# A change to a kernel

A Trainium2 kernel in raw Bass. Each change is traced through the code before it is run; then its result is given, and at the end why.

## The inputs

From the reference program:

~~~python
kernel_name = 'mk_gnn_ffn_d1_gnn_r8_1ee2d4'
~~~

The reference program's inputs, by name, type and shape:

~~~text
x: float32 [1250, 512]
src: int32 [41250]
dst: int32 [41250]
L0_gnn_wc: float32 [512, 512]
L0_gnn_wn: float32 [512, 512]
L0_gnn_bias: float32 [512]
L0_ffn_Wr: float32 [512, 8]
L0_ffn_br: float32 [8]
L0_ffn_W1: float32 [8, 512, 512]
L0_ffn_b1: float32 [8, 512]
L0_ffn_W2: float32 [8, 512, 512]
L0_ffn_b2: float32 [8, 512]
~~~

## The kernel

This version passes the check below. Parts that the changes do not touch are left out, as marked.

~~~python
import numpy as np
import concourse.bass as bass
from concourse import mybir
from contextlib import ExitStack
P = 128
H = 512
KC = H // P
N = 1250
E_EDGES = 41250
NEXP = 8
NT = -(-N // P)
LAST = N - (NT - 1) * P
NS = NT * P
# ... lines 14 to 21 left out
WC = WIN * SB
# ... lines 23 to 25 left out
ROW = H + 2
TOKT = (N - NEXP) // P + NEXP
SLOTS = TOKT * P
PAD_SRC, PAD_DST = 16384, 8192
N_PAD_EDGES = ETP * P - E_EDGES
EPS = 1e-5
# ... lines 32 to 39 stand in the diff
ACT_TILES_0 = [r for r in range(TPC) if r % 8]
BASE = [P * r // TPC - MARGIN for r in range(TPC)]
# ... lines 42 to 56 left out
T_TRI = T_ID + P
T_IOTA = T_TRI + P
# ... lines 59 to 65 stand in the diff
T_WIDE = HB * P
def tables():
    t = np.zeros((P, T_COLS + T_WIDE), np.float32)
    p = np.arange(P)
    t[:, T_ID:T_ID + P] = np.eye(P)
    t[:, T_TRI:T_TRI + P] = p[:, None] < p[None, :]
    t[:, T_IOTA:T_IOTA + WC] = np.arange(WC)
# ... lines 73 to 81 stand in the diff
    t[:, T_DIFF:T_DIFF + P] = d
    t[:, T_TRI8:T_COLS] = np.tril(np.ones((NEXP, NEXP)), -1).reshape(-1)
    t[:, T_COLS:] = np.arange(T_WIDE)
    return t
def wait_for(eng, sem, n):
    if not isinstance(n, int) or n > 0:
        eng.wait_ge(sem, n)
# ... lines 89 to 98 stand in the diff
    ALU, ACT, AX = mybir.AluOpType, mybir.ActivationFunctionType, mybir.AxisListType.X
    beta_rows = nc.dram_tensor("beta_rows", (NS, H), f32, kind="Internal").ap()
    node_rows = nc.dram_tensor("node_rows", (NS, ROW), f32, kind="Internal").ap()
    ctx = ExitStack()
    with ctx:
        def sb(name, shape, dt):
            return ctx.enter_context(nc.sbuf_tensor(name, shape, dt))
        def pb(name, shape, dt=f32):
            return ctx.enter_context(nc.psum_tensor(name, shape, dt))
        def sem(name):
# ... lines 109 to 118 left out
        with nc.sbuf_tensor("adj", [P, NT, NS], f16) as adj:
            with nc.sbuf_tensor("w_graph", [P, 2, KC, H], f32) as w_graph:
                pass
            with nc.sbuf_tensor("lhs", [P, 2, NT, P], f32r) as lhs:
                pass
        wn_sb, wc_sb = w_graph[:, 0, :, :], w_graph[:, 1, :, :]
        mid = sb("mid", [P, NT * NS // 2 + 2 * KC * H], f32)
        rows = mid[:, 0:TOKT * ROW].rearrange("p (j c) -> p j c", j=TOKT)
# ... lines 127 to 132 left out
        gather_at = mid[:, g0 + ETP:g0 + 2 * ETP].bitcast(i32)
        xrow = sb("xrow", [P, NT * ROW], f32)
        X = xrow[:, :].rearrange("p (i c) -> p i c", i=NT)
        xT = sb("xT", [P, KC * P], f32)
        y_out = xrow[:, 0:H]
        b2_b = xrow[:, NT * ROW - NEXP * H:]
        hid = sb("hid", [P, H], f32)[:, :]
        xn = sb("xn", [P, H], f32)
        bias_b = sb("bias_b", [P, H], f32)
# ... lines 142 to 148 stand in the diff
        not_top = tabs[:, T_PLACE:T_PLACE + NT * NEXP].rearrange("p (i e) -> p i e", i=NT)
        tri8 = tabs[:, T_TRI8:T_COLS].rearrange("p (e f) -> p e f", e=NEXP)
        padding = tabs[:, T_PAD:T_PAD + NT]
        diff = sb("diff", [P, P], f16)
        trib = sb("trib", [P, P], bf16)
        onesb = sb("onesb", [P, P], bf16)
        onesf = sb("onesf", [P, P], f32)
        iota16 = sb("iota16", [P, WC], f16)
        r0 = W1_LATE * KC * H
        raw = w1_sb[:, r0:r0 + 2 * 3 * P].bitcast(i32).rearrange("p (a c) -> p a c", a=2)
        rawf = w1_sb[:, r0 + 6 * P:r0 + 12 * P].rearrange("p (a c) -> p a c", a=2)
        lane = w1_sb[:, r0 + 12 * P:r0 + 12 * P + ETP].bitcast(i32)
        block_i = w1_sb[:, r0 + 16 * P:r0 + 16 * P + ETP].bitcast(i32)
        missed = w1_sb[:, r0 + 20 * P:r0 + 20 * P + ETP]
        src_i = lists[:, 0:ETP].bitcast(i32)
# ... lines 164 to 174 left out
        flag_i = sb("flag_i", [P, 1], i32)
# ... lines 176 to 180 left out
        gather_col = sb("gather_col", [P, 1], i32)
        wr_sb = sb("wr_sb", [P, KC, NEXP], f32)
# ... lines 183 to 195 stand in the diff
        tiles_to = sb("tiles_to", [P, NEXP], f32)
        first_slot = sb("first_slot", [P, NEXP], f32)
        past = carve(TOKT * NEXP).rearrange("p (j e) -> p j e", j=TOKT)
        exp_f = sb("exp_f", [P, TOKT], f32)
        exp_i = sb("exp_i", [P, TOKT], i32)
        exp_hot = carve(TOKT * NEXP).rearrange("p (j e) -> p j e", j=TOKT)
        b1_sel = sb("b1_sel", [P, TOKT, KC], f32)
        b1_col = sb("b1_col", [P, KC], f32)
# ... lines 204 to 215 stand in the diff
        bankT = pb("bankT", [P, H])
        bankB = pb("bankB", [P, H])
        bankC = pb("bankC", [P, H])
        bankR = pb("bankR", [P, H])
        names = """src_loaded dst_loaded tables_loaded small_loaded wc_loaded w1_loaded w2_loaded pad_rows_zero
            edge_pads_set iota_ready consts_ready edges_float edges_turned src_out dst_out stats_ready
            var_ready std_ready rstd_ready xn_ready bias_added xT_turned xT_ready beta_done beta_hi
# ... lines 223 to 229 stand in the diff
            b1col_ready""".split()
        S = {n: sem(n) for n in names}
        x_loaded = [sem(f"x_loaded{i}") for i in range(NT)]
        wn_loaded = [sem(f"wn_loaded{c}") for c in range(KC)]
        rows_got = [sem(f"rows_got{j}") for j in range(AHEAD)]
        def s(name):
            return S[name]
# ... lines 237 to 240 left out
        def _(sp):
            sp.dma_start(X[:, 0, 0:H], x[0:P, :]).then_inc(x_loaded[0], 16)
            sp.wait_ge(s("edge_pads_set"), 1)
            for a, (ids, loaded) in enumerate(((src, "src_loaded"), (dst, "dst_loaded"))):
# ... lines 245 to 247 left out
                full = (E_EDGES - 2 * P * P) // P
                at = (2 * P + full) * P
                sp.dma_start(raw[0:full, a, 2 * P:3 * P],
                             ids[2 * P * P:at].rearrange("(t e) -> t e", e=P)).then_inc(s(loaded), 16)
                sp.dma_start(raw[full:full + 1, a, 2 * P:2 * P + E_EDGES - at],
                             ids[at:E_EDGES].rearrange("(t e) -> t e", t=1)).then_inc(s(loaded), 16)
# ... lines 254 to 273 left out
            def store_rows():
                with sp.Fori(0, NT) as i:
                    sp.wait_ge(s("x1_kept"), i + 1)
                    sp.wait_ge(s("rows_kept"), i + 1)
                    sp.dma_start(node_rows[bass.ds(i * P, P), :],
                                 X[:, bass.ds(i, 1), :].squeeze(1)).then_inc(s("rows_stored"), 16)
# ... lines 280 to 282 left out
            with sp.Else():
                sp.wait_ge(s("lhs_ready"), 3)
                sp.dma_start(wide_iota, tab[:, T_COLS:]).then_inc(s("wide_loaded"), 16)
                def store_beta(i):
                    sp.wait_ge(s("beta_whole"), i + 1)
                    sp.dma_start(beta_rows[bass.ds(i * P, P), :], whole_beta).then_inc(s("beta_stored"), 16)
# ... lines 289 to 301 left out
        def _(pool):
            pool.dma_start(tabs[:, :], tab[:, 0:T_COLS]).then_inc(s("tables_loaded"), 16)
# ... lines 304 to 309 left out
            pool.dma_start(br_b[:, :], br.partition_broadcast(P)).then_inc(s("small_loaded"), 16)
            pool.dma_start(wr_sb[:, :, :], Wr.rearrange("(k p) n -> p k n", p=P)).then_inc(s("small_loaded"), 16)
            pool.dma_start(b1_rows[:, :], b1.rearrange("e (c p) -> (e c) p", p=P)).then_inc(s("small_loaded"), 16)
            def take_wait(took, col):
                pool.tensor_tensor(taker[:, col:col + 1], eps[:, :], eps[:, :], ALU.add).then_inc(took, 1)
            last_node, last_beta = pool.to_reg(N - 1), pool.to_reg(NS - 1)
            pool.wait_ge(s("small_loaded"), 64)
            with pool.Fori(0, NT) as i:
                pool.wait_ge(s("xn_ready"), i + 1)
                pool.tensor_tensor(X[:, bass.ds(i, 1), 0:H].squeeze(1), X[:, bass.ds(i, 1), 0:H].squeeze(1),
                                   bias_b[:, :], ALU.add).then_inc(s("bias_added"), 1)
# ... lines 321 to 324 left out
            with pool.Else():
                pool.wait_ge(s("beta_stored"), 16 * NT)
                pool.wait_ge(s("slow_lists"), 2)
                def gather(t, h):
                    wait_for(pool, s("edge_summed"), t + h * ETP)
                    pool.tensor_copy(gather_col[:, :], gather_at[:, bass.ds(t, 1)]).then_inc(s("col_ready"), 1)
# ... lines 331 to 336 left out
                for h in range(2):
                    gather(0, h)
# ... lines 339 to 348 stand in the diff
                pool.indirect_dma_start(rows[:, j, :], None, node_rows,
                                        bass.IndirectOffsetOnAxis(ap=node_i[:, j:j + 1], axis=0),
# ... lines 351 to 359 left out
            with pool.Fori(1, TOKT) as j:
                store_result(j)
        @block.scalar
        def _(act):
            def bank_evac(c, q):
                nc.scalar.activation(chunk[:, :, q * QN:(q + 1) * QN],
                                     bankA[q][:, 0:QC].rearrange("p (d s) -> p s d", s=SB), ACT.Copy,
                                     accum_out=bank_sums[:, bass.ds(c * QB + q, 1)]).then_inc(s("bank_out"), 1)
            def turned_evac(c, k):
                n = min(TURN, SB - k * TURN) * P
                act.wait_ge(s("turned"), c * ROUNDS + (k + 1))
                nc.scalar.copy(adj[:, bass.ds(c, 1), k * TURN * P:k * TURN * P + n].squeeze(1),
                               bankR[:, 0:n]).then_inc(s("turned_out"), 1)
            def widen(i, par, d0=0, d1=NT):
                nc.scalar.copy(lhs[:, par, d0:d1, :], adj[:, d0:d1, bass.ds(i * P, P)]).then_inc(s("lhs_ready"), 1)
# ... lines 375 to 390 left out
            def body(i, first=False, final=False):
# ... lines 392 to 414 left out
                nc.scalar.copy(beta[:, 0, bass.ds(i, 1), :].squeeze(1), bankB[:, :]).then_inc(s("beta_hi"), 1)
# ... lines 416 to 449 left out
            def second_norm(i):
                act.wait_ge(s("var2_ready"), i + 1)
                nc.scalar.activation(std2[:, :], mv2[:, 1:2], ACT.Sqrt, bias=eps[:, 0:1]).then_inc(s("std2_ready"), 1)
                nc.scalar.copy(X[:, bass.ds(i, 1), 0:H].squeeze(1), part[:, :]).then_inc(s("x1_kept"), 1)
                act.wait_ge(s("xn2_turned"), i + 1)
                wait_for(act, s("logits_done"), i)
# ... lines 456 to 476 left out
            act.wait_ge(s("shift_ready"), 1)
            nc.scalar.activation(expo[:, :, :], shifted[:, :, :], ACT.Exp).then_inc(s("exp_ready"), 1)
# ... lines 479 to 481 left out
            def relu(j):
                act.wait_ge(s("h_turned"), j + 1)
                act.wait_ge(s("b1col_ready"), j + 1)
                for c in range(KC):
                    last = nc.scalar.activation(hidT[:, c * P:(c + 1) * P], bankC[:, c * P:(c + 1) * P], ACT.Relu,
# ... lines 487 to 489 left out
            with act.Fori(0, TOKT - 1) as j:
# ... lines 491 to 494 left out
        def _(dve):
            V = nc.vector
            ch = Chain(dve, s("dve_pre"))
# ... lines 498 to 500 left out
            dve.wait_ge(s("stats_ready"), 1)
            V.bn_aggr(mv[:, :], stats[:, :]).then_inc(s("var_ready"), 1)
# ... lines 503 to 509 stand in the diff
            dve.wait_ge(s("rstd_ready"), 1)
            V.tensor_scalar(xn[:, :], X[:, 0, 0:H], mv[:, 0:1], rstd[:, :], ALU.subtract,
                            ALU.mult).then_inc(s("xn_ready"), 1)
# ... lines 513 to 521 left out
            V.tensor_scalar(lane_half[:, :], lane, 0.5, None, ALU.add)
            dve.wait_ge(s("dst_out"), 1)
            ch.link(V.scalar_tensor_tensor(key, dst_f, float(SB), block_i, ALU.mult, ALU.add))
            V.tensor_tensor(key, key, tabs[:, T_BASE:T_BASE + ETP], ALU.subtract).then_inc(s("iota_ready"), 1)
            dve.wait_ge(s("iota_ready"), 2)
            def add_alpha(i):
                dve.wait_ge(s("alpha_done"), i + 1)
                dve.wait_ge(s("bias_added"), i + 1)
                V.tensor_tensor(X[:, bass.ds(i, 1), 0:H].squeeze(1), X[:, bass.ds(i, 1), 0:H].squeeze(1),
                                bankC[:, :], ALU.add).then_inc(s("alpha_added"), 1)
            def body(i, first=False, second=False, final=False):
                on_act = ACT_TILES_0 if first else ACT_TILES
                for g in range(NG):
# ... lines 535 to 546 left out
                    if g == 0:
                        if first:
                            dve.wait_ge(x_loaded[1], 16)
                        if not final:
                            V.bn_stats(stats[:, :], X[:, bass.ds(i + 1, 1), 0:H].squeeze(1)).then_inc(s("stats_ready"), 1)
# ... lines 552 to 555 left out
                    if g == 3 and not final:
                        dve.wait_ge(s("std_ready"), i + 2)
                        V.reciprocal(rstd[:, :], std[:, :]).then_inc(s("rstd_ready"), 1)
                    if g == 4 and not final:
                        dve.wait_ge(s("rstd_ready"), i + 2)
                        dve.wait_ge(s("xT_turned"), i + 1)
                        V.tensor_scalar(xn[:, :], X[:, bass.ds(i + 1, 1), 0:H].squeeze(1), mv[:, 0:1], rstd[:, :],
                                        ALU.subtract, ALU.mult).then_inc(s("xn_ready"), 1)
                    if g == 7 and second:
                        ch.link(V.tensor_scalar(missed, key, float(WC), None, ALU.is_ge))
                        ch.link(V.scalar_tensor_tensor(missed, key, 0.0, missed, ALU.is_lt, ALU.add))
                        V.tensor_reduce(checks[:, 0:1], missed, AX, ALU.add).then_inc(s("iota_ready"), 1)
                    if g == 9:
                        dve.wait_ge(s("beta_hi"), i + 1)
                        V.tensor_tensor(beta[:, 1, bass.ds(i, 1), :].squeeze(1), bankB[:, :],
                                        beta[:, 0, bass.ds(i, 1), :].squeeze(1), ALU.subtract).then_inc(s("beta_rest"), 1)
            body(0, first=True)
            dve.wait_ge(x_loaded[2], 16)
            body(1, second=True)
            for i in range(3, NT):
                dve.wait_ge(x_loaded[i], 16)
            with dve.Fori(2, NT - 1) as i:
# ... lines 578 to 581 left out
            ch.link(V.tensor_reduce(count[:, :], bank_sums[:, :], AX, ALU.max))
            V.tensor_scalar(checks[:, 1:2], count[:, :], float(ADJ_EXACT), None, ALU.is_ge).then_inc(s("sums_checked"), 1)
            dve.wait_ge(s("checks_summed"), 1)
            ch.link(V.tensor_reduce(flag_f[:, :], bankB[:, 0:2], AX, ALU.add))
            V.tensor_scalar(flag_i[:, :], flag_f[:, :], float(N_PAD_EDGES), None, ALU.subtract).then_inc(s("flag_ready"), 1)
            dve.wait_ge(s("b1_turned"), 1)
            V.tensor_copy(b1T[:, :], bankC[:, 0:NEXP * KC]).then_inc(s("b1_ready"), 1)
            def second_norm(i, ch):
# ... lines 590 to 592 left out
                dve.wait_ge(s("std2_ready"), i + 1)
                ch.link(V.reciprocal(mv2[:, 1:2], std2[:, :]))
# ... lines 595 to 600 stand in the diff
                def graph_out(i, par):
                    c = Chain(dve, s("dve_fast"), i * 4)
                    Xi = X[:, bass.ds(i, 1), 0:H].squeeze(1)
                    dve.wait_ge(s("counts_done"), i + 1)
                    c.link(V.tensor_tensor(count[:, :], bankA[2 + par][:, 0:1], padding[:, bass.ds(i, 1)], ALU.add))
                    c.link(V.reciprocal(rcount[:, :], count[:, :]))
                    dve.wait_ge(s("sums_done"), i + 1)
                    wait_for(dve, s("x1_kept"), i)
                    V.scalar_tensor_tensor(part[:, :], bankA[par][:, :], rcount[:, 0:1], Xi, ALU.mult, ALU.add).then_inc(s("x1_ready"), 1)
                    dve.wait_ge(s("x1_ready"), i + 1)
                    second_norm(i, c)
# ... lines 612 to 620 stand in the diff
                    wait_for(dve, s("beta_stored"), i * 16)
                    V.tensor_tensor(whole_beta, beta[:, 0, bass.ds(i, 1), :].squeeze(1),
                                    beta[:, 1, bass.ds(i, 1), :].squeeze(1), ALU.add).then_inc(s("beta_whole"), 1)
                rejoin(0)
                with dve.Fori(1, NT) as i:
                    rejoin(i)
                V.tensor_scalar(gather_at, dst_f, float(NS - 1), None, ALU.min).then_inc(s("slow_lists"), 1)
                dve.wait_ge(s("wide_loaded"), 16)
                for h in range(2):
                    V.tensor_scalar(src_rel, src_i, float(h * T_WIDE), None, ALU.subtract).then_inc(s("slow_lists"), 1)
                    dve.wait_ge(s("slow_lists"), 2 + h)
                    def wide(t):
                        wait_for(dve, s("edge_summed"), t + h * ETP)
                        V.tensor_scalar(wide_hot, wide_iota, src_rel[:, bass.ds(t, 1)], None,
                                        ALU.is_equal).then_inc(s("wide_ready"), 1)
                    wide(0)
                    with dve.Fori(1, ETP) as t:
                        wide(t)
                    dve.wait_ge(s("edge_summed"), (h + 1) * ETP)
                    c = Chain(dve, s("dve_slow"), 2 * HB * h)
                    sums = [bankA[0], bankA[1], bankA[2], bankA[3], bankT]
                    for b in range(HB):
                        i = h * HB + b
                        c.link(V.tensor_tensor(count[:, :], bankB[:, b:b + 1], padding[:, i:i + 1], ALU.add))
                        c.link(V.reciprocal(rcount[:, :], count[:, :]))
                        V.scalar_tensor_tensor(X[:, i, 0:H], sums[b][:, :], rcount[:, 0:1], X[:, i, 0:H],
                                               ALU.mult, ALU.add).then_inc(s("slow_x1"), 1)
                dve.wait_ge(s("slow_x1"), NT)
                def block_norm(i):
                    wait_for(dve, s("x1_kept"), i)
                    wait_for(dve, s("xn2_ready"), i)
                    V.tensor_copy(part[:, :], X[:, bass.ds(i, 1), 0:H].squeeze(1)).then_inc(s("x1_ready"), 1)
                    dve.wait_ge(s("x1_ready"), i + 1)
                    second_norm(i, Chain(dve, s("dve_slow"), 4 * HB + i * 2))
# ... lines 655 to 708 stand in the diff
                                    tiles_to[:, :].unsqueeze(1).broadcast_to(ft), ALU.is_ge))
            ch.link(V.tensor_reduce(exp_f[:, :], past[:, :, :], AX, ALU.add))
            ch.link(V.tensor_scalar(exp_f[:, :], exp_f[:, :], float(NEXP - 1), None, ALU.min))
            V.tensor_copy(exp_i[:, :], exp_f[:, :]).then_inc(s("experts_ready"), 1)
            ch.link(V.tensor_tensor(exp_hot[:, :, :], iota8.unsqueeze(1).broadcast_to(ft),
                                    exp_f[:, :].unsqueeze(2).broadcast_to(ft), ALU.is_equal))
            dve.wait_ge(s("b1_ready"), 1)
            b1v = b1T[:, :].rearrange("p (e c) -> p c e", c=KC)
            assert TOKT * NEXP <= H
            for c in range(KC):
                prod = (bias_b, part)[c % 2][:, 0:TOKT * NEXP].rearrange("p (j e) -> p j e", e=NEXP)
                ch.link(V.tensor_tensor(prod, exp_hot[:, :, :], b1v[:, c:c + 1, :].broadcast_to(ft), ALU.mult))
                last = V.tensor_reduce(b1_sel[:, :, c:c + 1].squeeze(2), prod, AX, ALU.add)
            ch.link(last)
            def xs_norm(j):
                wait_for(dve, s("xs_turned"), j)
                r = rows[:, bass.ds(j, 1), :].squeeze(1)
                V.tensor_scalar(xn[:, :], r[:, 0:H], r[:, H:H + 1], r[:, H + 1:H + 2], ALU.subtract,
                                ALU.mult).then_inc(s("xs_ready"), 1)
            def h_evac(j):
                dve.wait_ge(s("h_done"), j + 1)
                V.tensor_copy(hid, bankB[:, :]).then_inc(s("h_out"), 1)
                wait_for(dve, s("hT_ready"), j)
                V.tensor_copy(b1_col[:, :], b1_sel[:, bass.ds(j, 1), :].squeeze(1)).then_inc(s("b1col_ready"), 1)
            def add_b2(j):
                e = dve.value_load(exp_i[0:1, bass.ds(j, 1)], min_val=0, max_val=NEXP - 1)
                r = rows[:, bass.ds(j, 1), 0:H].squeeze(1)
                V.scalar_tensor_tensor(r, b2_b[:, bass.ds(e * H, H)], gate_s[:, bass.ds(j, 1)], r, ALU.mult,
                                       ALU.add).then_inc(s("b2_added"), 1)
            def result(j):
# ... lines 739 to 741 left out
                r = rows[:, bass.ds(j, 1), :].squeeze(1)
                V.tensor_copy(row_at[:, :], out_i[:, bass.ds(j, 1)])
                V.scalar_tensor_tensor(y_out, bankA[0][:, :], gate_s[:, bass.ds(j, 1)], r[:, 0:H], ALU.mult,
# ... lines 745 to 755 stand in the diff
            dve.wait_ge(s("at_slots"), 2)
# ... lines 757 to 762 stand in the diff
                if first:
                    dve.wait_ge(s("b2_loaded"), 16)
# ... lines 765 to 770 left out
            with dve.Fori(AHEAD - 1, TOKT - 1) as j:
# ... lines 772 to 778 left out
        def _(pe):
            mm = nc.tensor.matmul
# ... lines 781 to 786 left out
            def turn(c, k):
                pe.wait_ge(s("bank_out"), (c + 1) * QB)
                wait_for(pe, s("turned_out"), c * ROUNDS + k)
                for b in range(k * TURN, min((k + 1) * TURN, SB)):
                    at = (b - k * TURN) * P
# ... lines 792 to 855 left out
            nc.tensor.transpose(bankC[:, 0:NEXP * KC], b1_rows[:, :], ident[0:NEXP * KC, 0:NEXP * KC]).then_inc(s("b1_turned"), 1)
            def partial(d, par=0):
                for a in range(2):
                    last = mm(bankA[par][:, :], lhs[:, par, d, :], beta[:, a, d, :], start=d == 0 and a == 0,
                              stop=True, skip_group_check=True)
# ... lines 861 to 871 left out
            mm(bankB[:, 0:2], onesf[:, :], checks[:, :], start=True, stop=True).then_inc(s("checks_summed"), 1)
# ... lines 873 to 878 left out
            def second_turn(i):
                pe.wait_ge(s("xn2_ready"), i + 1)
# ... lines 881 to 888 stand in the diff
                last.then_inc(s("logits_done"), 1)
            pe.wait_ge(s("beta_rest"), NT)
# ... lines 891 to 897 stand in the diff
                    last.then_inc(s("counts_done"), 1)
# ... lines 899 to 916 stand in the diff
                def edge(t, first=False):
                    pe.wait_ge(s("got_rows"), (t + 1) * 16)
                    pe.wait_ge(s("wide_ready"), t + 1)
                    for b in range(HB):
                        hot_b = wide_hot[:, b * P:(b + 1) * P]
                        mm(acc[b][:, :], hot_b, got_row, start=first, stop=True, skip_group_check=True)
                        last = mm(bankB[:, b:b + 1], hot_b, onesf[:, 0:1], start=first and b == 0, stop=True,
                                  skip_group_check=True)
                    last.then_inc(s("edge_summed"), 1)
                for h in range(2):
                    if h:
                        pe.wait_ge(s("slow_x1"), HB)
                    edge(h * ETP, first=True)
# ... lines 930 to 958 stand in the diff
                for c in range(KC):
                    last = nc.tensor.transpose(bankT[:, c * P:(c + 1) * P], xn[:, c * P:(c + 1) * P], ident)
                last.then_inc(s("xs_turned"), 1)
            def expert_of(j):
                return pe.value_load(exp_i[0:1, bass.ds(j, 1)], min_val=0, max_val=NEXP - 1)
            def up(j):
                e = expert_of(j)
                pe.wait_ge(s("xs_out"), j + 1)
                for c in range(KC):
                    last = mm(bankB[:, :], xT[:, c * P:(c + 1) * P], w1_sb[:, bass.ds(e * (KC * H) + c * H, H)],
                              start=c == 0, stop=c == KC - 1)
                last.then_inc(s("h_done"), 1)
            def down(j):
# ... lines 972 to 974 left out
                for c in range(KC):
                    last = mm(bankA[0][:, :], hidT[:, c * P:(c + 1) * P], w2_sb[:, bass.ds(e * (KC * H) + c * H, H)],
                              start=c == 0, stop=c == KC - 1)
                last.then_inc(s("y_done"), 1)
            def h_turn(j):
                pe.wait_ge(s("h_out"), j + 1)
                for c in range(KC):
                    last = nc.tensor.transpose(bankC[:, c * P:(c + 1) * P], hid[:, c * P:(c + 1) * P], ident)
                last.then_inc(s("h_turned"), 1)
            pe.wait_ge(s("experts_ready"), 1)
            xs_turn(0)
            pe.wait_ge(s("w1_loaded"), 16 * NEXP)
# ... lines 987 to 993 stand in the diff
            pe.wait_ge(s("w2_loaded"), 16 * NEXP)
            down(0)
            h_turn(1)
            with pe.Fori(2, TOKT - 1) as j:
# ... lines 998 to 1007 left out
def kernel(**inputs):
# ... lines 1009 to 1012 left out
    for name in _INS:
        a = np.ascontiguousarray(inputs[name])
# ... lines 1015 to 1023 left out
~~~

## The check

Each version is built for the chip and then run in the instruction-level simulator with its race detector on. The run must end, and the outputs must be finite and agree with the reference within bounds. A version can fail by a data race, a semaphore race, a deadlock, NaN or inf, wrong values, a read of memory that it has not written, or a refusal by the build. The simulator fills memory that was never written with NaN and refuses most reads of bytes that still belong to an earlier tile. The race detector takes semaphore waits and drains, with what follows from them, as order. Queue order serves between TensorE's matmuls and transposes, except in the row-tile case below; on another engine it does not order a compute instruction's write after an earlier compute instruction's read, whatever the distance. It also counts as data races, when nothing orders them, two engines on one PSUM bank and 32-partition quadrant, reads included; two matmuls from different row tiles of one tiling mode into one bank and quadrant; and two Pool instructions in which different Q7 cores both read or both write the same 16 partitions, the cores being counted from each operand's start partition. A wait on an engine's compute instruction covers its earlier compute instructions. Most reads of SBUF or PSUM bytes last written under another tensor's name are refused, padding included.

## Change 1, to the kernel above

~~~diff
--- before.py
+++ after.py
@@ -32,8 +32,8 @@
 HB = NT // 2
 TURN = 4
 ROUNDS = -(-SB // TURN)
-NPAY = 6
-POOL_HOTS = 3
+NPAY = 4
+GATE_SCALE = 8192.0
 AHEAD = 4
 ADJ_EXACT = 2048
 ACT_TILES = [r for r in range(TPC) if (r + 1) * 20 // TPC > r * 20 // TPC]
@@ -59,7 +59,7 @@
 T_BASE = T_IOTA + WC
 T_PAD = T_BASE + ETP
 T_PAY = T_PAD + NT
-T_PLACE = T_PAY + NT * NPAY
+T_PLACE = T_PAY + 2 * NT
 T_DIFF = T_PLACE + NT * NEXP
 T_TRI8 = T_DIFF + P
 T_COLS = T_TRI8 + NEXP * NEXP
@@ -73,9 +73,8 @@
     t[:, T_BASE:T_BASE + ETP] = [SB * (P * i + b) for i in range(NT) for b in BASE]
     tok = P * np.arange(NT)[None, :] + p[:, None]
     t[:, T_PAD:T_PAD + NT] = tok >= N
-    pay = np.zeros((P, NT, NPAY))
-    pay[:, :, 0], pay[:, :, 1], pay[:, :, 2] = (tok - tok % P) * (tok < N), p[:, None] * (tok < N), tok < N
-    t[:, T_PAY:T_PAY + NT * NPAY] = pay.reshape(P, -1)
+    t[:, T_PAY:T_PAY + NT] = (tok + 1) * (tok < N)
+    t[:, T_PAY + NT:T_PLACE] = (tok < N) * GATE_SCALE
     t[:, T_PLACE:T_DIFF] = (np.arange(NEXP) + NEXP - 1 + 8 * NEXP * (tok >= N)[:, :, None]).reshape(P, -1)
     d = np.eye(P) / 2 - np.eye(P, k=-1) / 2
     d[0, P - 1] = 0.5
@@ -89,10 +88,14 @@
 class Chain:
     def __init__(self, eng, sem, base=0):
         self.eng, self.sem, self.base, self.n = eng, sem, base, 0
-    def link(self, ins):
+    def mark(self, ins):
         self.n += 1
         ins.then_inc(self.sem, 1)
-        self.eng.wait_ge(self.sem, self.base + self.n)
+        return self.n
+    def need(self, n):
+        self.eng.wait_ge(self.sem, self.base + n)
+    def link(self, ins):
+        self.need(self.mark(ins))
 def build(nc, x, src, dst, wc, wn, bias, Wr, br, W1, b1, W2, b2, tab, out):
     f32, bf16, f16, i32 = mybir.dt.float32, mybir.dt.bfloat16, mybir.dt.float16, mybir.dt.int32
     f32r = mybir.dt.float32r
@@ -142,7 +145,7 @@
         part = sb("part", [P, H], f32)
         hidT = part[:, :]
         chunk = sb("chunk", [P, SB, P], f16)
-        lane_hot = chunk[:, :, :].bitcast(bf16)
+        lane_hot = chunk[:, :, :]
         tabs = sb("tabs", [P, T_COLS], f32)
         ident = tabs[:, T_ID:T_ID + P]
         iota8 = tabs[:, T_IOTA:T_IOTA + NEXP]
@@ -183,13 +186,15 @@
         br_b = sb("br_b", [P, NEXP], f32)
         b1_rows = sb("b1_rows", [NEXP * KC, P], f32)
         b1T = sb("b1T", [P, NEXP * KC], f32)
-        used = [TOKT * ROW]
+        used = [max(TOKT * ROW, NT * NS // 2 + 2 * NT * P)]
         def carve(n):
             used[0] += n
             assert used[0] <= NT * NS // 2 + 2 * KC * H
             return mid[:, used[0] - n:used[0]]
         logit, eqmax, shifted, expo, place = (carve(NT * NEXP).rearrange("p (i e) -> p i e", i=NT) for _ in range(5))
         hot = sb("hot", [P, NT, NEXP], bf16)
+        hot_sum = sb("hot_sum", [P, NT, NEXP], bf16)
+        token_scale = tabs[:, T_PAY + NT:T_PLACE]
         top, best, esum, slot_f = (sb(n, [P, NT], f32) for n in ("top", "best", "esum", "slot_f"))
         tiles_i = sb("tiles_i", [P, NEXP], i32)
         before = sb("before", [P, NEXP, NEXP], f32)
@@ -204,12 +209,14 @@
         row_at = sb("row_at", [P, 1], i32)
         gate = sb("gate", [P, NT], f32)
         gate_rest = sb("gate_rest", [P, NT], f32)
-        pay = sb("pay", [P, NT, NPAY], bf16)
-        slot_tile, slot_lane_f = sb("slot_tile", [P, NT], i32), sb("slot_lane_f", [P, NT], f32)
+        pay = sb("pay", [P, NT, NPAY], f16)
+        rank_tile, slot_lane = sb("rank_tile", [P, NT], i32), sb("slot_lane", [P, NT, 2], f16)
+        slot_tile = sb("slot_tile", [P, NT], f32)
         tile_hot = carve(NT * TOKT).rearrange("p (i j) -> p i j", i=NT)
-        sent = carve(NT * NPAY * TOKT // 2).bitcast(bf16).rearrange("p (i v j) -> p i v j", i=NT, v=NPAY)
+        sent = carve(NT * NPAY * TOKT // 2).bitcast(f16).rearrange("p (i v j) -> p i v j", i=NT, v=NPAY)
         got = carve(3 * TOKT).rearrange("p (v j) -> p v j", v=3)
         out_f = sb("out_f", [P, TOKT], f32)
+        empty = sb("empty", [P, TOKT], f32)
         node_i, out_i = sb("node_i", [P, TOKT], i32), sb("out_i", [P, TOKT], i32)
         gate_s = sb("gate_s", [P, TOKT], f32)
         bankA = [pb(f"bankA{q}", [P, H]) for q in range(QB)]
@@ -223,7 +230,7 @@
             beta_rest lhs_ready alpha_done alpha_added hot_ready tiles_done bank_out turned turned_out
             sums_checked checks_summed flag_ready dve_pre took took_slow counts_done sums_done x1_ready
             x1_kept dve_fast dve_slow var2_ready std2_ready xn2_ready xn2_turned xT2_ready logits_done
-            shift_ready exp_ready chosen ranked dve_route slots_ready lanes_ready experts_ready b1_ready
+            shift_ready exp_ready chosen hot_summed ranked routed dve_route lanes_ready experts_ready b1_ready
             b1_turned b2_loaded b2_added stairs_ready rows_kept rows_stored later_rows sent_ready at_slots
             nodes_ready xs_ready xs_turned xs_out h_done h_out h_turned hT_ready y_done y_ready y_stored
             beta_whole beta_stored wide_loaded slow_lists col_ready got_rows wide_ready edge_summed slow_x1
@@ -339,10 +346,6 @@
                     with pool.Fori(1, ETP) as t:
                         gather(t, h)
             pool.nop()
-            pool.wait_ge(s("slots_ready"), 1)
-            for i in range(POOL_HOTS):
-                last = pool.tensor_scalar(lane_hot[:, i, :], iota16[:, 0:P], slot_lane_f[:, i:i + 1], None, ALU.is_equal)
-            last.then_inc(s("lanes_ready"), 1)
             pool.wait_ge(s("rows_stored"), 16 * NT)
             pool.wait_ge(s("nodes_ready"), 1)
             for j in range(TOKT):
@@ -503,7 +506,8 @@
             dve.wait_ge(s("tables_loaded"), 16)
             V.tensor_copy(iota16[:, :], tabs[:, T_IOTA:T_IOTA + WC])
             V.tensor_copy(trib[:, :], tabs[:, T_TRI:T_TRI + P])
-            V.tensor_copy(pay[:, :, :], tabs[:, T_PAY:T_PAY + NT * NPAY].rearrange("p (i v) -> p i v", i=NT))
+            V.tensor_copy(pay[:, :, 0], tabs[:, T_PAY:T_PAY + NT])
+            V.memset(hot_sum[:, 0, :], 0.0).then_inc(s("hot_summed"), 1)
             V.tensor_copy(diff[:, :], tabs[:, T_DIFF:T_DIFF + P]).then_inc(s("iota_ready"), 1)
             dve.wait_ge(s("std_ready"), 1)
             V.reciprocal(rstd[:, :], std[:, :]).then_inc(s("rstd_ready"), 1)
@@ -595,6 +599,24 @@
                 wait_for(dve, s("xn2_turned"), i)
                 V.tensor_scalar(xn[:, :], part[:, :], mv2[:, 0:1], mv2[:, 1:2], ALU.subtract, ALU.mult).then_inc(s("xn2_ready"), 1)
                 V.tensor_copy(X[:, bass.ds(i, 1), H:H + 2].squeeze(1), mv2[:, :]).then_inc(s("rows_kept"), 1)
+            def choose(i):
+                c = Chain(dve, s("routed"), i * 5)
+                of = bass.ds(i, 1)
+                dve.wait_ge(s("logits_done"), i + 1)
+                mine = logit[:, of, :].squeeze(1)
+                c.link(V.tensor_tensor(mine, bankB[:, bass.ds(i * NEXP, NEXP)], br_b[:, :], ALU.add))
+                c.link(V.tensor_reduce(top[:, of], mine, AX, ALU.max))
+                at_top = eqmax[:, of, :].squeeze(1)
+                c.link(V.tensor_scalar(at_top, mine, top[:, of], None, ALU.is_equal))
+                c.link(V.scalar_tensor_tensor(place[:, of, :].squeeze(1), at_top, -float(NEXP - 1),
+                                              not_top[:, of, :].squeeze(1), ALU.mult, ALU.add))
+                c.link(V.tensor_reduce(best[:, of], place[:, of, :].squeeze(1), AX, ALU.min))
+                V.tensor_scalar(hot[:, of, :].squeeze(1), iota8, best[:, of], None, ALU.is_equal).then_inc(s("chosen"), 1)
+            def add_hot(i):
+                dve.wait_ge(s("chosen"), i + 1)
+                dve.wait_ge(s("hot_summed"), i + 1)
+                V.tensor_tensor(hot_sum[:, bass.ds(i + 1, 1), :].squeeze(1), hot_sum[:, bass.ds(i, 1), :].squeeze(1),
+                                hot[:, bass.ds(i, 1), :].squeeze(1), ALU.add).then_inc(s("hot_summed"), 1)
             dve.wait_ge(s("flag_ready"), 1)
             slow = dve.value_load(flag_i[0:1, 0:1], min_val=0, max_val=1 << 30)
             with dve.If(slow == 0):
@@ -612,9 +634,13 @@
                     assert c.n == 4
                 graph_out(0, 0)
                 graph_out(1, 1)
+                choose(0)
+                add_hot(0)
                 with dve.Fori(1, NT // 2) as m:
                     for par in range(2):
                         graph_out(m * 2 + par, par)
+                        choose(m * 2 + (par - 1))
+                        add_hot(m * 2 + (par - 1))
             with dve.Else():
                 dve.wait_ge(s("lhs_ready"), 3)
                 def rejoin(i):
@@ -655,54 +681,71 @@
                 block_norm(0)
                 with dve.Fori(1, NT) as i:
                     block_norm(i)
+                    choose(i - 1)
+                    add_hot(i - 1)
             dve.nop()
             ch = Chain(dve, s("dve_route"))
-            dve.wait_ge(s("logits_done"), NT)
             full = [P, NT, NEXP]
             def over_exp(ap):
                 return ap.unsqueeze(2).broadcast_to(full)
-            def over_tiles(ap):
-                return ap.unsqueeze(1).broadcast_to(full)
-            logits = bankB[:, 0:NT * NEXP].rearrange("p (i e) -> p i e", e=NEXP)
-            ch.link(V.tensor_tensor(logit[:, :, :], logits, over_tiles(br_b[:, :]), ALU.add))
-            ch.link(V.tensor_reduce(top[:, :], logit[:, :, :], AX, ALU.max))
+            ranks = bankC[:, 0:NT * NEXP].rearrange("p (i e) -> p i e", e=NEXP)
+            def rank_of(i0, i1):
+                picked = ch.mark(V.tensor_tensor(past[:, i0:i1, :], ranks[:, i0:i1, :], hot[:, i0:i1, :], ALU.mult))
+                ch.need(picked)
+                return ch.mark(V.tensor_reduce(slot_f[:, i0:i1], past[:, i0:i1, :], AX, ALU.add))
+            def tile_of(i0, i1):
+                return ch.mark(V.tensor_scalar(rank_tile[:, i0:i1], slot_f[:, i0:i1], P / 2 - 0.5, 1.0 / P, ALU.subtract,
+                                               ALU.mult))
+            def lane_of(i0, i1):
+                two = [P, i1 - i0, 2]
+                return ch.mark(V.scalar_tensor_tensor(slot_lane[:, i0:i1, :],
+                                                      rank_tile[:, i0:i1].unsqueeze(2).broadcast_to(two), -float(P),
+                                                      slot_f[:, i0:i1].unsqueeze(2).broadcast_to(two), ALU.mult, ALU.add))
+            def lane_hots(i0, i1):
+                n = i1 - i0
+                pairs = [P, n, P // 2, 2]
+                return V.tensor_tensor(lane_hot[:, i0:i1, :].rearrange("p i (h t) -> p i h t", t=2),
+                                       iota16[:, 0:P].rearrange("p (h t) -> p h t", t=2).unsqueeze(1).broadcast_to(pairs),
+                                       slot_lane[:, i0:i1, :].unsqueeze(2).broadcast_to(pairs), ALU.is_equal)
+            dve.wait_ge(s("ranked"), NT - 1)
+            ch.need(rank_of(0, NT - 1))
+            ch.need(tile_of(0, NT - 1))
+            ch.need(lane_of(0, NT - 1))
+            lane_hots(0, NT - 1).then_inc(s("lanes_ready"), 1)
+            choose(NT - 1)
             V.tensor_tensor(shifted[:, :, :], logit[:, :, :], over_exp(top[:, :]), ALU.subtract).then_inc(s("shift_ready"), 1)
-            ch.link(V.tensor_tensor(eqmax[:, :, :], logit[:, :, :], over_exp(top[:, :]), ALU.is_equal))
-            ch.link(V.scalar_tensor_tensor(place[:, :, :], eqmax[:, :, :], -float(NEXP - 1), not_top, ALU.mult, ALU.add))
-            ch.link(V.tensor_reduce(best[:, :], place[:, :, :], AX, ALU.min))
-            V.tensor_tensor(hot[:, :, :], over_tiles(iota8), over_exp(best[:, :]), ALU.is_equal).then_inc(s("chosen"), 1)
-            dve.wait_ge(s("exp_ready"), 1)
-            ch.link(V.tensor_reduce(esum[:, :], expo[:, :, :], AX, ALU.add))
-            ch.link(V.reciprocal(gate[:, :], esum[:, :]))
-            ch.link(V.tensor_tensor(gate[:, :], gate[:, :], pay[:, :, 2], ALU.mult))
-            dve.wait_ge(s("ranked"), 1)
-            ch.link(V.tensor_scalar(tiles_i[:, :], bankC[:, P:P + NEXP], P / 2 - 0.5, 1.0 / P, ALU.add, ALU.mult))
-            ch.link(V.tensor_tensor(before[:, :, :], tri8, tiles_i[:, :].unsqueeze(1).broadcast_to([P, NEXP, NEXP]), ALU.mult))
-            ch.link(V.tensor_reduce(first_slot[:, :], before[:, :, :], AX, ALU.add))
-            ch.link(V.scalar_tensor_tensor(place[:, :, :], over_tiles(first_slot[:, :]), float(P),
-                                           bankC[:, 0:NT * NEXP].rearrange("p (i e) -> p i e", e=NEXP), ALU.mult, ALU.add))
-            ch.link(V.tensor_tensor(place[:, :, :], place[:, :, :], hot[:, :, :], ALU.mult))
-            ch.link(V.tensor_reduce(slot_f[:, :], place[:, :, :], AX, ALU.add))
-            ch.link(V.tensor_scalar(slot_tile[:, :], slot_f[:, :], P / 2 - 0.5, 1.0 / P, ALU.subtract, ALU.mult))
-            V.scalar_tensor_tensor(slot_lane_f[:, :], slot_tile[:, :], -float(P), slot_f[:, :], ALU.mult,
-                                   ALU.add).then_inc(s("slots_ready"), 1)
-            dve.wait_ge(s("slots_ready"), 1)
+            dve.wait_ge(s("ranked"), NT)
+            tiled = ch.mark(V.tensor_scalar(tiles_i[:, :], bankC[:, P:P + NEXP], P / 2 - 0.5, 1.0 / P, ALU.add, ALU.mult))
+            ranked = rank_of(NT - 1, NT)
+            ch.need(tiled)
+            counted = ch.mark(V.tensor_tensor(before[:, :, :], tri8,
+                                              tiles_i[:, :].unsqueeze(1).broadcast_to([P, NEXP, NEXP]), ALU.mult))
+            ch.need(ranked)
+            placed = tile_of(NT - 1, NT)
+            ch.need(counted)
+            firsts = ch.mark(V.tensor_reduce(first_slot[:, :], before[:, :, :], AX, ALU.add))
+            ch.need(placed)
+            laned = lane_of(NT - 1, NT)
+            ch.need(firsts)
+            held = ch.mark(V.tensor_tensor(place[:, :, :], hot[:, :, :], first_slot[:, :].unsqueeze(1).broadcast_to(full),
+                                           ALU.mult))
+            ch.need(laned)
+            lane_hots(NT - 1, NT).then_inc(s("lanes_ready"), 1)
+            ch.need(held)
+            ch.link(V.tensor_reduce(slot_tile[:, :], place[:, :, :], AX, ALU.add))
+            ch.link(V.tensor_tensor(slot_tile[:, :], slot_tile[:, :], rank_tile[:, :], ALU.add))
             sh = [P, NT, TOKT]
-            V.tensor_tensor(tile_hot[:, :, :], tabs[:, T_IOTA:T_IOTA + TOKT].unsqueeze(1).broadcast_to(sh),
-                            slot_tile[:, :].unsqueeze(2).broadcast_to(sh), ALU.is_equal)
-            for i in range(POOL_HOTS, NT):
-                last = V.tensor_scalar(lane_hot[:, i, :], iota16[:, 0:P], slot_lane_f[:, i:i + 1], None, ALU.is_equal)
-            ch.link(last)
-            def send(v):
-                sh = [P, NT, NPAY // 2, TOKT]
-                V.tensor_tensor(sent[:, :, v:v + NPAY // 2, :], tile_hot[:, :, :].unsqueeze(2).broadcast_to(sh),
-                                pay[:, :, v:v + NPAY // 2].unsqueeze(3).broadcast_to(sh), ALU.mult).then_inc(s("sent_ready"), 1)
-            send(0)
+            ch.link(V.tensor_tensor(tile_hot[:, :, :], tabs[:, T_IOTA:T_IOTA + TOKT].unsqueeze(1).broadcast_to(sh),
+                                    slot_tile[:, :].unsqueeze(2).broadcast_to(sh), ALU.is_equal))
+            V.tensor_tensor(sent[:, :, 0, :], tile_hot[:, :, :], pay[:, :, 0].unsqueeze(2).broadcast_to(sh),
+                            ALU.mult).then_inc(s("sent_ready"), 1)
             dve.wait_ge(s("at_slots"), 1)
-            V.tensor_copy(node_i[:, :], bankC[:, 2 * P:2 * P + TOKT]).then_inc(s("nodes_ready"), 1)
+            V.tensor_scalar(node_i[:, :], bankC[:, 2 * P:2 * P + TOKT], 1.0, 0.0, ALU.subtract,
+                            ALU.max).then_inc(s("nodes_ready"), 1)
+            V.tensor_scalar(empty[:, :], bankC[:, 2 * P:2 * P + TOKT], 0.0, float(SLOTS), ALU.is_equal, ALU.mult)
             dve.wait_ge(s("nodes_ready"), 1)
-            ch.link(V.scalar_tensor_tensor(out_f[:, :], bankC[:, 2 * P + TOKT:2 * P + 2 * TOKT], -float(SLOTS), node_i[:, :], ALU.mult, ALU.add))
-            V.tensor_scalar(out_i[:, :], out_f[:, :], float(SLOTS), None, ALU.add)
+            ch.link(V.tensor_copy(out_f[:, :], node_i[:, :]))
+            V.tensor_tensor(out_i[:, :], out_f[:, :], empty[:, :], ALU.add)
             ft = [P, TOKT, NEXP]
             ch.link(V.tensor_tensor(tiles_to[:, :], first_slot[:, :], tiles_i[:, :], ALU.add))
             ch.link(V.tensor_tensor(past[:, :, :], tabs[:, T_IOTA:T_IOTA + TOKT].unsqueeze(2).broadcast_to(ft),
@@ -745,11 +788,17 @@
                                        ALU.add).then_inc(s("y_ready"), 1)
             dve.wait_ge(rows_got[0], 16)
             xs_norm(0)
-            ch.link(V.tensor_copy(pay[:, :, 3], gate[:, :]))
-            ch.link(V.tensor_tensor(gate_rest[:, :], gate[:, :], pay[:, :, 3], ALU.subtract))
-            ch.link(V.tensor_copy(pay[:, :, 4], gate_rest[:, :]))
-            ch.link(V.tensor_tensor(pay[:, :, 5], gate_rest[:, :], pay[:, :, 4], ALU.subtract))
-            send(NPAY // 2)
+            dve.wait_ge(s("exp_ready"), 1)
+            ch.link(V.tensor_reduce(esum[:, :], expo[:, :, :], AX, ALU.add))
+            ch.link(V.reciprocal(gate[:, :], esum[:, :]))
+            ch.link(V.tensor_tensor(gate[:, :], gate[:, :], token_scale, ALU.mult))
+            ch.link(V.tensor_copy(pay[:, :, 1], gate[:, :]))
+            ch.link(V.tensor_tensor(gate_rest[:, :], gate[:, :], pay[:, :, 1], ALU.subtract))
+            ch.link(V.tensor_copy(pay[:, :, 2], gate_rest[:, :]))
+            ch.link(V.tensor_tensor(pay[:, :, 3], gate_rest[:, :], pay[:, :, 2], ALU.subtract))
+            sh = [P, NT, NPAY - 1, TOKT]
+            V.tensor_tensor(sent[:, :, 1:NPAY, :], tile_hot[:, :, :].unsqueeze(2).broadcast_to(sh),
+                            pay[:, :, 1:NPAY].unsqueeze(3).broadcast_to(sh), ALU.mult).then_inc(s("sent_ready"), 1)
             dve.wait_ge(rows_got[1], 16)
             xs_norm(1)
             h_evac(0)
@@ -757,6 +806,7 @@
             ch.link(V.tensor_copy(got[:, :, :], bankR[:, 0:3 * TOKT].rearrange("p (v j) -> p v j", v=3)))
             ch.link(V.tensor_tensor(gate_s[:, :], got[:, 0, :], got[:, 1, :], ALU.add))
             ch.link(V.tensor_tensor(gate_s[:, :], gate_s[:, :], got[:, 2, :], ALU.add))
+            ch.link(V.tensor_scalar(gate_s[:, :], gate_s[:, :], 1.0 / GATE_SCALE, None, ALU.mult))
             def step(j, first=False):
                 xs_norm(j + 1)
                 h_evac(j)
@@ -881,8 +931,16 @@
                 for c in range(KC):
                     last = nc.tensor.transpose(bankT[:, c * P:(c + 1) * P], xn[:, c * P:(c + 1) * P], ident)
                 last.then_inc(s("xn2_turned"), 1)
+            def rank(i):
+                pe.wait_ge(s("chosen"), i + 1)
+                pe.wait_ge(s("hot_summed"), i + 1)
+                at = bankC[:, bass.ds(i * NEXP, NEXP)]
+                mm(at, trib[:, :], hot[:, bass.ds(i, 1), :].squeeze(1), start=True, stop=True, skip_group_check=True)
+                return mm(at, onesb[:, :], hot_sum[:, bass.ds(i, 1), :].squeeze(1), start=False, stop=True,
+                          skip_group_check=True)
             def router(i):
                 pe.wait_ge(s("xT2_ready"), i + 1)
+                wait_for(pe, s("chosen"), i)
                 for c in range(KC):
                     last = mm(bankB[:, bass.ds(i * NEXP, NEXP)], xT[:, c * P:(c + 1) * P], wr_sb[:, c, :],
                               start=c == 0, stop=c == KC - 1)
@@ -891,7 +949,7 @@
             pe.wait_ge(s("flag_ready"), 1)
             slow = pe.value_load(flag_i[0:1, 0:1], min_val=0, max_val=1 << 30)
             with pe.If(slow == 0):
-                def sums(i, par, first=False):
+                def sums(i, par, first=False, second=False):
                     for d in range(NT):
                         last = mm(bankA[2 + par][:, 0:1], adj[:, d, bass.ds(i * P, P)], onesb[:, 0:1], start=d == 0,
                                   stop=d == NT - 1, skip_group_check=True)
@@ -899,18 +957,22 @@
                     pe.wait_ge(s("lhs_ready"), i + 2)
                     for d in range(NT - 1 if first else 0, NT):
                         last = partial(d, par)
+                        if d == 2 and not first and not second:
+                            rank(i - 2).then_inc(s("ranked"), 1)
                         if d == HB and not first:
                             second_turn(i - 1)
                     last.then_inc(s("sums_done"), 1)
                     if not first:
                         router(i - 1)
                 sums(0, 0, first=True)
-                sums(1, 1)
+                pe.wait_ge(s("b1_ready"), 1)
+                sums(1, 1, second=True)
                 with pe.Fori(1, NT // 2) as m:
                     for par in range(2):
                         pe.wait_ge(s("x1_ready"), m * 2 + (par - 1))
                         sums(m * 2 + par, par)
                 second_turn(NT - 1)
+                rank(NT - 2).then_inc(s("ranked"), 1)
                 router(NT - 1)
             with pe.Else():
                 acc = [bankA[0], bankA[1], bankA[2], bankA[3], bankT]
@@ -930,29 +992,25 @@
                     with pe.Fori(1, ETP) as t:
                         edge(t + h * ETP)
                 pe.wait_ge(s("slow_x1"), NT)
-                with pe.Fori(0, NT) as i:
+                pe.wait_ge(s("b1_ready"), 1)
+                second_turn(0)
+                router(0)
+                with pe.Fori(1, NT) as i:
                     second_turn(i)
                     router(i)
+                    rank(i - 1).then_inc(s("ranked"), 1)
             pe.nop()
-            pe.wait_ge(s("chosen"), 1)
-            hv = hot[:, :, :].rearrange("p i e -> p (i e)")
-            W = NT * NEXP
-            mm(bankC[:, 0:W], trib[:, :], hv, start=True, stop=True, skip_group_check=True)
-            for k in range(1, NT):
-                mm(bankC[:, k * NEXP:W], onesb[:, :], hv[:, 0:W - k * NEXP], start=False, stop=True,
-                   skip_group_check=True)
-            for k in range(NT):
-                last = mm(bankC[:, P:P + NEXP], onesb[:, :], hv[:, k * NEXP:(k + 1) * NEXP], start=False, stop=True,
-                          skip_group_check=True)
-            last.then_inc(s("ranked"), 1)
-            pe.wait_ge(s("lanes_ready"), 1)
+            rank(NT - 1)
+            mm(bankC[:, P:P + NEXP], onesb[:, :], hot_sum[:, NT - 1, :], start=False, stop=True, skip_group_check=True)
+            mm(bankC[:, P:P + NEXP], onesb[:, :], hot[:, NT - 1, :], start=False, stop=True,
+               skip_group_check=True).then_inc(s("ranked"), 1)
             def to_slots(v, at, n):
                 for i in range(NT):
                     last = mm(at, lane_hot[:, i, :], sent[:, i, v:v + n, :].rearrange("p v j -> p (v j)"),
                               start=i == 0 and v > 0, stop=True, skip_group_check=True)
                 return last
+            pe.wait_ge(s("lanes_ready"), 2)
             pe.wait_ge(s("sent_ready"), 1)
-            to_slots(1, bankC[:, 2 * P:2 * P + 2 * TOKT], 2)
             to_slots(0, bankC[:, 2 * P:2 * P + TOKT], 1).then_inc(s("at_slots"), 1)
             def xs_turn(j):
                 pe.wait_ge(s("xs_ready"), j + 1)
@@ -987,7 +1045,7 @@
             up(0)
             xs_turn(1)
             pe.wait_ge(s("sent_ready"), 2)
-            to_slots(3, bankR[:, 0:3 * TOKT], 3).then_inc(s("at_slots"), 1)
+            to_slots(1, bankR[:, 0:3 * TOKT], NPAY - 1).then_inc(s("at_slots"), 1)
             h_turn(0)
             up(1)
             xs_turn(2)
~~~

### Trace

1. The hunks, in order.
- Constants: `NPAY` 6 to 4, `POOL_HOTS` removed, `GATE_SCALE` added; the table's pay area becomes `2 * NT` columns (token+1, and scale).
- `Chain` gains `mark` and `need`.
- `lane_hot` becomes the f16 `chunk` without a bitcast; the `carve` base moves; new `hot_sum`, `empty`, `slot_lane`, `rank_tile`; `slot_tile` becomes f32; `pay` and `sent` become f16.
- Semaphores: `slots_ready` goes; `hot_summed` and `routed` come.
- Pool loses its lane hots.
- DVE: pay and hot_sum setup, `choose`/`add_hot` per block, a new routing tail, and the gate moved after `xs_norm(0)`.
- PE: `rank(i)` writes bankC per block, `router` waits for `chosen`, and `to_slots` is rearranged.

2. Sizes. E_EDGES, N and NT: NT = ceil(1250/128) = 10, NS = 1280, LAST = 98. TOKT = (1250-8)//128+8 = 9+8 = 17. SLOTS = 2176. mid holds 10*1280/2 + 2*4*512 = 6400+4096 = 10496 floats. TOKT*ROW = 17*514 = 8738. New base max(8738, 6400+2*10*128 = 8960) = 8960. Carves: 5*80 = 400, past 136, exp_hot 136, tile_hot 170, sent 10*4*17/2 = 340, got 51: 1233. 8960+1233 = 10193, below 10496. It fits, and the carve starts past adj (6400) and lhs (2560 words). So carved logit, eqmax and place may be written while PE still reads adj and lhs.

3. Slow path overlap. What else lies in mid there? `g0`, wide_hot, src_rel stand in omitted lines 127 to 132. `choose` runs in the block_norm loop and, for the last block, behind it, after `slow_x1` reached NT and so after the edge sums. Those reads are over. The old code also wrote the carves after that. Does the check take the slow path? N_PAD_EDGES comparison normally gives flag 0.

4. Names: adj, lhs and w_graph are scoped tensors over the bytes, and `mid` a later tensor over them. The carves read only what they write through `mid`: logit written by `choose`, eqmax, shifted, expo, place, past, exp_hot, tile_hot, sent, got. `past` is written by `rank_of` at `[:, i0:i1, :]` with NT = 10 ≤ TOKT, shape [P,TOKT,NEXP]; the later `past` write covers all 17. w_graph spans which bytes? The block is 2*4*512 = 4096 words at 6400 or at adj's end, 6400..10496, so overlapping carves. wn_sb and wc_sb are read by PE for beta/alpha, all done before `flag_ready`, since DVE waits for `checks_summed`, a PE matmul after beta and alpha work. Closed: DVE's wait on PE's matmul covers PE's earlier matmuls.

5. tabs columns. T_PLACE = T_PAY + 2*NT; table writes T_PAY:T_PAY+NT and T_PAY+NT:T_PLACE, shapes [P,10]. T_WIDE at T_COLS onward follows. `pay[:, :, 0]` gets (tok+1) up to 1250 as f16: exact to 2048. Gate at 8192*gate, gate between 1/8 and 1, fits f16 (max 65504). Three f16 pieces: residual up to 4, then 2^-9; sum precise. `got` sums in fp32, scaled by 1/8192. Padding: scale 0, token 0.

6. Semaphore `hot_summed`. Setup memset increments to 1; add_hot(i) waits i+1 and adds to i+2. In the fast path, add_hot runs for i = 0, then m=1: par 0 gives choose(1), par 1 choose(2); m=4: choose(7), choose(8). So add_hot(8) gives hot_sum[9], hot_summed = 10. `choose(NT-1)` = 9 later. rank(9) waits chosen 10 and hot_summed 10. Good. Chain `routed` base i*5: choose has five links. Good. Chain dve_fast: graph_out has `i*4`, unaffected.

7. PE order, fast path. sums(0), sums(1, second): at d=HB=5 second_turn(0), afterwards router(0). m=1, par 0: waits x1_ready 1, sums(2): at d==2 rank(0), waits chosen 1 and hot_summed 1. DVE: graph_out(0), graph_out(1), choose(0) needs logits_done 1 from router(0), which follows sums(1). graph_out(1) needs sums_done 2, and its second_norm waits xn2_turned 1 (second_turn(0), in sums(1)) and var/std2. Fine; then choose(0) → chosen 1. PE sums(2), rank(0) waits for chosen 1: DVE reaches that since graph_out(1) needs nothing later from PE. Next par=1: x1_ready 2 is `m*2+par-1` = 2. PE in sums(2): d==5 second_turn(1) needs xn2_ready 2 from graph_out(1): yes. router(1): xT2_ready 2, chosen 1. DVE graph_out(2) needs sums_done 3, then choose(1) needs logits_done 2 from router(1) after sums(2). PE sums(3): counts_done, lhs_ready, rank(1) needs chosen 2. Graph_out(2)'s second_norm waits xn2_turned 2: done in sums(2). No cycle. Last: sums(9) does rank(7), second_turn(8), router(8); after it second_turn(9) needs xn2_ready 10 from graph_out(9); rank(8) needs chosen 9 from choose(8), needing logits_done 9 from router(8): done; router(9) waits chosen 9. ranked = 9 after rank(8); DVE `ranked` ≥ NT-1 = 9. Then choose(9), then PE rank(9).

8. Is ACT blocking? It waits for `logits_done` i before overwriting xT in second_norm; x1_kept precedes. ACT second_norm(i) waits xn2_turned i+1, logits_done i. ACT widening lhs in the loop stands in omitted lines; PE's sums(2) needs lhs_ready 4, as before.

9. bankB races. choose(i) reads bankB on DVE after logits_done i+1; PE's next bankB write is router(i+1), which waits for chosen i+1. Covered. Reads end before chosen's increment, since the chain waits on the first link. router's start=True clears bank bits; earlier groups are complete. Closed.

10. bankC. rank writes bankC from sums(2) on. The earlier user b1_turned transposes into bankC, and DVE copies it out with `b1_ready`; PE waits for `b1_ready` 1 before sums(1). ACT's second_norm evacuating xn2 uses bankT (unshown). DVE reads bankC in rank_of(0,9), waiting ranked 9: PE's next bankC write is rank(9), waiting for chosen 10. choose(9) comes after `ch.need(lane_of)`, so the read is complete. Then rank(9) start=True clears the bank's bits; its second matmul adds at its columns 72..80. Then [P, P:P+8] matmul start=False: the bit is clear because rank(9)'s start cleared the bank, so it overwrites; then adds hot. Totals right. ranked becomes 10 there.

11. DVE reads bankC: tiles_i and rank_of(9,10) after ranked 10. PE next bankC write: to_slots(0) after lanes_ready 2 and sent_ready 1; both after. start is False for v=0: columns 256..273 have clear bits since rank(9)'s clear. First matmul overwrites, others add. Good. `hot_sum` excludes block i: rank(i) = strict prefix in block + ones*hot_sum[i]. Correct.

12. Build legality: dtype of `hot_sum` bf16 add: counts per lane ≤ 9, exact. Low-precision concern: tensor_tensor ADD is not a reduce. Matmul of `lane_hot` f16 with `sent` f16: both f16. `tensor_scalar` with scale 0.0/max into i32 fine. `rank_tile` i32 rounding (rank-63.5)/128: rank 0 gives -0.496 → 0; 127 → 0.496 → 0. slot_lane f16 ≤127. slot_tile = first + rank_tile: mixed f32/i32 on the vector engine converts. `slot_tile` write in place same pattern. Broadcast access: slot_lane unsqueeze(2) gives [P,n,64,2]; four dims including partition. `sent[:, :, 1:4, :]` 4-D as before.

13. Unordered neighbours on DVE. `choose`: hot's iota write after best is linked. `shifted` reads logit, top: linked; choose(9)'s `c.link` covers. `place` in held writes after choose's reads of place; best's link is waited. `laned` waits ranked (past for 9) and placed. `slot_tile` reduce needs held. `rank_tile` [9] read covered by later needs. `tiles_to` reads tiles_i: covered. `past` later write: earlier read covered. `sent` slice 1:4 second write reads pay 1..3; the last write, pay 3, linked. `out_i`: reads `empty`, whose write precedes out_f's link; covered. `gate` etc. chained. shift: `expo` by ACT, waited. lane_hot writes over `chunk`: ACT's evac and PE reads finished before.

14. Does `lane_hots` write chunk under the same name with f16? Yes. pay[:,:,0] write before sent: many waits later. `hot_sum[:, 0]` memset is waited on at hot_summed 1. Pay's removed column 2 is replaced by token_scale. `pay[:, :, 1]` unread before written.

15. node_i for padding lanes: max(t-1, 0) = 0, empty gives 2176: out_i = 2176, out of bounds relative to N-1 limit, as the old code's SLOTS did. For a token: t-1. DVE's `nodes_ready` read of bankC beside PE: PE after at_slots goes to xs_turn (bankT), up (bankB), h_turn into bankC needing h_out, after DVE's `empty` read in queue order, and h_out comes from h_evac after many links. to_slots(1) on bankR: start i==0.

16. bankB reuse: up(0) writes bankB after `xs_out`, long after choose(9)'s read. `bias_b`/`part` unaffected. Slow path: PE router(i) waits chosen i; DVE block_norm(i) precedes choose(i-1); PE second_turn(i) then router(i), then rank(i-1); block_norm(1) needs xn2_turned 1 and x1_kept only. No cycle; b1_ready comes earlier on DVE.

17. Forecast. Riskiest is `rank` writing bankC inside the sums loop while DVE works; `pe.wait_ge(s("b1_ready"), 1)` and the `chosen` waits close it. In-loop values of `par - 1` with m give the right block. Omitted ACT lines could touch carved space, but nothing printed points there. A pass is likeliest.

Verdict before the run: it passes the check (chance of passing: 77 in 100).

### Result

The version passed the check.

## Why change 1 passed

A near version read memory that it had not written, or went out of bounds:

~~~text
RuntimeError: Attempt to read data for sbuf tensor lhs (id: 13) accessed memory that's potentially conflicting with
  - mid (line 108, 
~~~

From that version to this one:

~~~diff
--- before.py
+++ after.py
@@ -187,5 +187,5 @@
         b1_rows = sb("b1_rows", [NEXP * KC, P], f32)
         b1T = sb("b1T", [P, NEXP * KC], f32)
-        used = [TOKT * ROW]
+        used = [max(TOKT * ROW, NT * NS // 2 + 2 * NT * P)]
         def carve(n):
             used[0] += n
~~~

The easiest place to break was the start of the carved scratch. `adj` takes `NT * NS // 2` = 6400 words of each partition and `lhs`, [P, 2, NT, P] in f32r, the next 2560, so it ends at word 8960. `mid` lies over both.

`choose(i)` now writes `logit` and `eqmax`, pieces of `mid`, inside the block loop, while later `sums` still multiply from `lhs`. With `used = [TOKT * ROW]` the carve starts at 17 * 514 = 8738. `logit` is then words 8738 to 8817 and `eqmax` 8818 to 8897, both inside the second half of `lhs` (7680 to 8959).

The near version differs only in that line, and its message names a read of `lhs` conflicting with `mid`. The instruction pair is not printed; likely a `partial` matmul on `lhs` after a `choose` write. The rule comes from the stated check and the message: most reads of bytes last written under another tensor's name are refused.

`used = [max(TOKT * ROW, NT * NS // 2 + 2 * NT * P)]` moves the base to 8960, past `lhs`. The carves total 1233 words and end at 10193, below 10496. The old kernel kept base 8738 safely because its logits were written after `dve.wait_ge(s("logits_done"), NT)`, behind the last `sums`.

On a chip. No chip run of this version is shown, and a pass in the simulator leaves that open.

The trace in hindsight. Step 2 decided it: it computes base 8960 and says the carve starts past `adj` and `lhs`, which the near version's message confirms. Step 17 instead ranks `rank` on bankC as riskiest.

Step 5 is false in "residual up to 4, then 2^-9": f16 spacing in 4096 to 8192 is 4, so rounding leaves at most 2, and the second piece leaves at most 2^-11. Step 16 is false in "needs xn2_turned 1 and x1_kept only": `block_norm(1)` also waits for `xn2_ready` 1, `x1_ready` 2 and `std2_ready` 2; no cycle follows.

Step 3's zero flag is a guess, and steps 4 and 8 lean partly on left-out lines. The pass settles the bankB and bankC doubts on the path run.

To carry over. When work is moved into a loop that overlaps earlier phases, recount in words where its scratch lies against every tensor sharing those bytes that the loop still reads; a base that was safe after the loop may not be safe within it.
